# Two gated cross-attention layers, each followed by a mixture-of-experts block

A Trainium2 kernel in raw Bass, and a series of changes to it. Each change is traced through the code, then its result is given.

The run has B = 8, INNER = 1024 and E = 8, so H = 16, GROUPS = 4 and STEPS = 32; one Python list, `schedule`, fixes the order in which PE, VectorE, ScalarE and GPSIMD each walk their own streams. Every PSUM fill has a bank and a fill number from `plan`, and `bank_full` and `bank_read` counts order the filling engine against the draining engine. `add_units` emits the "up" chunks of a unit, then one list from `between`, then the "down" of the unit before it, then one more list, so each unit offers two slots; units 0-7, 8-15, 16-24 and 25-33 are the four expert passes, and the layer-3 passes begin with the shared expert, index 8. Before the "up" chunks of a pass (n, p), PE waits for VectorE's step ("xT", n, p). VectorE drains each "down" bank into `x`, scaled by `wts` for a routed expert. VectorE's step ("xbias", 0) waits for the "rows" loads, prepares the output bias in `x` and fills the gate `gA` that every "y0" update reads.

## The inputs

The reference program's inputs, by name, type and shape:

~~~text
x: float32 [8, 128, 128]
ctx_1024: float32 [8, 120, 128]
g_xattn: float32 [2]
g_ffn: float32 [2]
L0_xattn_ln_gamma: float32 [128]
L0_xattn_ln_beta: float32 [128]
L0_xattn_w_q: float32 [128, 1024]
L0_xattn_w_kv: float32 [128, 2048]
L0_xattn_w_out: float32 [1024, 128]
L0_xattn_b_out: float32 [128]
L0_xattn_gate: float32 [1]
L0_ffn_gate_w: float32 [128, 8]
L0_ffn_gate_b: float32 [8]
L0_ffn_w1: float32 [8, 128, 256]
L0_ffn_b1: float32 [8, 256]
L0_ffn_w2: float32 [8, 256, 128]
L0_ffn_b2: float32 [8, 128]
L1_xattn_Wq: float32 [128, 128]
L1_xattn_bq: float32 [128]
L1_xattn_Wk: float32 [128, 128]
L1_xattn_bk: float32 [128]
L1_xattn_Wv: float32 [128, 128]
L1_xattn_bv: float32 [128]
L1_ffn_Wr1: float32 [128, 32]
L1_ffn_br1: float32 [32]
L1_ffn_Wr2: float32 [32, 8]
L1_ffn_br2: float32 [8]
L1_ffn_Ws1: float32 [128, 512]
L1_ffn_bs1: float32 [512]
L1_ffn_Ws2: float32 [512, 128]
L1_ffn_bs2: float32 [128]
L1_ffn_We1: float32 [8, 128, 512]
L1_ffn_be1: float32 [8, 512]
L1_ffn_We2: float32 [8, 512, 128]
L1_ffn_be2: float32 [8, 128]
~~~

## The kernel

This version passes the check below. Parts that the changes do not touch are left out, as marked.

~~~python
import concourse.bass as bass
from concourse import mybir
from contextlib import ExitStack
F32 = mybir.dt.float32
F32R = mybir.dt.float32r
U32 = mybir.dt.uint32
ALU = mybir.AluOpType
ACT = mybir.ActivationFunctionType
AX = mybir.AxisListType.X
BANKS = 8
EPS = 1e-5
CUR=[None]; REC=[]
def _m(nc,dst,l,r,**k):
    REC.extend([CUR[0]]); return nc.tensor.matmul(dst,l,r,**k)
def _t(nc,*a,**k):
    REC.append(CUR[0]); return nc.tensor.transpose(*a,**k)
def flamingo_kernel(nc: bass.Bass, t, out: bass.AP):
    B, TOK, C = t["x"].shape
    SK = t["ctx_1024"].shape[1]
    INNER = t["L0_xattn_w_q"].shape[1]
    DH = 64
    H = INNER // DH
    CH = INNER // 128
    N = B * TOK
    HALF = N // 2
    HB = B // 2
    KHALF = HB * SK
    SCALE0 = float(DH) ** -0.5
    SCALE1 = float(C) ** -0.5
    E = t["L0_ffn_w1"].shape[0]
    HID0 = t["L0_ffn_w1"].shape[2]
    HC0 = HID0 // 128
    HID1 = t["L1_ffn_We1"].shape[2]
    HC1 = HID1 // 128
    R1 = t["L1_ffn_Wr1"].shape[1]
    HG = 4
    GROUPS = H // HG
    STEPS = B * GROUPS
    LT, LPV, LY = 3, 4, 7
    X0, X0N = "x", "x normed"
    schedule = []
    def expert_units(n, p):
        count = E if n == 1 else E + 1
        return [(n, p, (e if n == 1 else (e - 1) % count)) for e in range(count)]
    def route_items(n, p):
        return [("logits", n, p), ("top", n, p), ("weights", n, p), ("wT", n, p), ("b2", n, p)]
    def norm_items(n, p):
        return [("stats", n, p), ("xhat", n, p), ("xT", n, p)]
    units = expert_units(1, 0) + expert_units(1, 1) + expert_units(3, 0) + expert_units(3, 1)
    unit_at = {unit: u for u, unit in enumerate(units)}
    chunks_of = {1: HC0, 3: HC1}
    def add_units(mine, between):
        rest = list(between)
        def some():
            if rest:
                schedule.extend(rest.pop(0))
        for n, p, e in mine:
            u = unit_at[(n, p, e)]
            schedule.extend(("up", n, p, e, c) for c in range(chunks_of[n]))
            some()
            if u:
                schedule.append(("down", *units[u - 1]))
            some()
        return rest
    def one_by_one(items):
        return [[item] for item in items]
    schedule += [("ctxT", 0), ("split", "w_v", 0), ("split", "w_v", 1), ("ctxT", 1)]
    schedule += [("v0", 0, 0), ("v0", 0, 1), ("stats", X0, 0), ("v0", 1, 0), ("v0", 1, 1)]
    schedule += [("split", "w_k", 0), ("xhat", X0, 0), ("stats", X0, 1), ("v0", 2, 0), ("v0", 2, 1)]
    schedule += [("stats", X0N, 0), ("split", "w_k", 1), ("xhat", X0, 1), ("v0", 3, 0), ("v0", 3, 1)]
    schedule += [("cols",), ("xhat", X0N, 0), ("stats", X0N, 1), ("v0", 4, 0), ("v0", 4, 1)]
    schedule += [("split", "w_q", 0), ("xhat", X0N, 1), ("split", "w_q", 1)]
    schedule += [("v0", b, p) for b in range(5, B) for p in range(2)]
    for c in range(CH):
        schedule += [("k0", c, p) for p in range(2)]
        schedule += {3: [("xT", 0, 0)], 4: [("xT", 0, 1)], 5: [("xbias", 0)]}.get(c, [])
    for c in range(CH):
        schedule += [("q0", c, p) for p in range(2)]
        if c == CH - 2:
            schedule.append(("attend", 0))
    beside = norm_items(1, 0) + route_items(1, 0)
    first_done = HB * GROUPS - 1 + LY + 1
    tail = expert_units(1, 0)[:3]
    for i in range(1, STEPS + LY):
        schedule.append(("attend", i))
        if i in (6, 8, 10, 12):
            schedule.append(("split", "w1", (i - 6) // 2))
        if i >= first_done and beside:
            schedule.append(beside.pop(0))
        if i > STEPS and i % 2 == 0:
            add_units([tail.pop(0)], [])
    n_tail = 3 - len(tail)
    rest = add_units(expert_units(1, 0)[n_tail:], one_by_one(
        norm_items(1, 1) + route_items(1, 1) + [("k1", 0), ("v1", 0), ("k1", 1), ("v1", 1)]))
    attend1 = {p: norm_items(2, p) + [("q1", p), ("s1", p), ("pT1", p), ("o1", p)] for p in range(2)}
    into_ff1 = {p: norm_items(3, p) + [("xbias", 3, p), ("r1", p)] + route_items(3, p) for p in range(2)}
    splits = [("split", "we1", e) for e in [E, *range(E)]]
    chain = rest + [[], []] + one_by_one(attend1[0] + into_ff1[0])
    rest = add_units(expert_units(1, 1), [splits[k:k + 1] + items for k, items in enumerate(chain)])
    rest = add_units(expert_units(3, 0), rest + one_by_one(attend1[1] + into_ff1[1]))
    add_units(expert_units(3, 1), rest)
    schedule.append(("down", *units[-1]))
    def by_scalar(item):
        if item[0] == "v0":
            return item[2] == 1 or item[1] <= 4
        return item[2] == 1
    fill_at = {}
    fills_of_bank = [0] * BANKS
    def plan(key, bank):
        fill_at[key] = (bank, fills_of_bank[bank])
        fills_of_bank[bank] += 1
    FILLS = ("ctxT", "cols", "v0", "k0", "xT", "q0", "logits", "wT", "b2", "k1", "v1", "q1", "s1", "pT1", "o1",
             "r1", "up")
    turn = 0
    for item in schedule:
        if item[0] in FILLS:
            plan(item, turn % 6)
            turn += 1
        elif item[0] == "down":
            plan(item, 6 + unit_at[item[1:]] % 2)
        elif item[0] == "attend":
            i = item[1]
            if i < STEPS:
                plan(("s0", i), i % 2)
            if 0 <= i - LT < STEPS:
                plan(("pT0", i - LT), 2 + i % 2)
            if 0 <= i - LPV < STEPS and (i - LPV) % 2:
                plan(("o0", i - LPV), 4 + (i - LPV) // 2 % 2)
            if 0 <= i - LY < STEPS and (i - LY) % GROUPS == GROUPS - 1:
                plan(("y0", (i - LY) // GROUPS), 6 + (i - LY) // GROUPS % 2)
    with ExitStack() as ctx:
        def sb(name, shape, dt=F32):
            return ctx.enter_context(nc.sbuf_tensor(f"{name}_sb", shape, dt))
        def sem(name):
            return ctx.enter_context(nc.semaphore(name))
        bank = [ctx.enter_context(nc.psum_tensor(f"bank{i}", [128, 512], F32)) for i in range(BANKS)]
        bank_full = [sem(f"bank_full{i}") for i in range(BANKS)]
        bank_read = [sem(f"bank_read{i}") for i in range(BANKS)]
        def ps(key):
            return bank[fill_at[key][0]]
        def full(key):
            return bank_full[fill_at[key][0]]
        def read(key):
            return bank_read[fill_at[key][0]]
        def wait_full(eng, key):
            b, n = fill_at[key]
            eng.wait_ge(bank_full[b], n + 1)
        def wait_read(eng, key):
            b, n = fill_at[key]
            eng.wait_ge(bank_read[b], n + 1)
        def open_bank(eng, key):
            b, n = fill_at[key]
            if n:
                eng.wait_ge(bank_read[b], n)
            return bank[b]
# ... lines 156 to 174 left out
        ROW_G = ROW_BS1 + HC1
        ROWS = ROW_G + 5
# ... lines 177 to 206 left out
        with ExitStack() as turn1:
            def sb1(name, shape, dt=F32):
                return turn1.enter_context(nc.sbuf_tensor(f"{name}_sb", shape, dt))
# ... lines 210 to 222 left out
        with ExitStack() as turn1:
            qT = sb1("qT", [128, CH, N])
            kT = sb1("kT", [128, CH, B * SK])
            v0 = sb1("v0", [SK, B, H, DH])
        we1 = sb("we1", [C, E + 1, HID1])
        we1_hi, we1_lo = sb("we1_hi", [C, E + 1, HID1], F32R), sb("we1_lo", [C, E + 1, HID1], F32R)
        hT = sb("hT", [128, 2, HC1, HALF])
        q1T = sb("q1T", [C, N])
        k1T = sb("k1T", [C, B * SK])
        v1 = sb("v1", [SK, B, C])
        p1 = sb("p1", [128, B, SK])
        pT1 = sb("pT1", [SK, B, 128])
        r1T = sb("r1T", [R1, N])
        oT = w_kv[:, :].rearrange("p (r c q) -> p r c q", r=2, q=128)
        pT0_in_w_q = w_q[0:SK, :].rearrange("p (r h q) -> p r h q", r=2, q=128)
        pT0 = [pT0_own[:, 0], pT0_own[:, 1], pT0_in_w_q[:, 0], pT0_in_w_q[:, 1]]
        split_turn = {0: 0, 1: 2, 3: 4}
        parts = {
            "w_v": (w_kv[:, INNER:], w_v_hi[:], w_v_lo[:]),
            "w_k": (w_kv[:, 0:INNER], w_k_hi[:], w_k_lo[:]),
            "w_q": (w_q[:], w_q_hi[:], w_q_lo[:]),
            "w1": tuple(w[:].rearrange("p e h -> p (e h)") for w in (w1, w1_hi, w1_lo)),
            "we1": tuple(w[:].rearrange("p e h -> p (e h)") for w in (we1, we1_hi, we1_lo)),
        }
        loaded = {}
        for name in ("ctx", "x", "w_v", "w_k", "w_q", "w_out", "cols", "w1", "w2", "we1", "we2", "wqkv1",
                     "router", "rows", "gates"):
            loaded[name] = sem(f"loaded_{name}")
        zeroed = sem("zeroed")
        ident_ready = sem("ident_ready")
        consts_ready = sem("consts_ready")
        exps0_ready = sem("exps0_ready")
        recip_ready = sem("recip_ready")
        tanh_ready = sem("tanh_ready")
        dve_chain = sem("dve_chain")
        act_chain = sem("act_chain")
        pool_chain = sem("pool_chain")
        var_ready = sem("var_ready")
        rstd_ready = sem("rstd_ready")
        xhat_ready = sem("xhat_ready")
        probs_ready = sem("probs_ready")
# ... lines 264 to 271 left out
        router_exp = sem("router_exp")
        weights_ready = sem("weights_ready")
        stored = sem("stored")
        def half_of(p):
            return slice(HB * p, HB * (p + 1))
        def bcast_rows(src, rows):
            return src.rearrange("(a n) -> a n", a=1).partition_broadcast(rows)
        block = ctx.enter_context(nc.Block())
        LOAD_COUNT = {"cols": 8, "rows": 5, "gates": 3, "router": 5, "wqkv1": 3, "we1": 2, "we2": 2}
        def wait_loaded(eng, name):
            eng.wait_ge(loaded[name], 16 * LOAD_COUNT.get(name, 1))
        row = lambda v: v.rearrange("(a n) -> a n", a=1)
        @block.sync
        def _(sp):
            def load(dst, src, name):
                sp.dma_start(dst, src).then_inc(loaded[name], 16)
            load(ctx_tok[:], t["ctx_1024"].rearrange("b s c -> s b c"), "ctx")
            load(x[:], t["x"].rearrange("b s c -> s b c"), "x")
            load(w_kv[:, INNER:], t["L0_xattn_w_kv"][:, INNER:], "w_v")
            load(w_kv[:, 0:INNER], t["L0_xattn_w_kv"][:, 0:INNER], "w_k")
            load(w_q[:], t["L0_xattn_w_q"], "w_q")
            sp.wait_ge(zeroed, 1)
            load(col_rows[ROW_B1:ROW_BE1, :], t["L0_ffn_b1"].rearrange("e (k p) -> (e k) p", p=128), "cols")
            load(col_rows[ROW_BE1:ROW_BS1, :], t["L1_ffn_be1"].rearrange("e (k p) -> (e k) p", p=128), "cols")
            load(col_rows[ROW_BS1:ROW_G, :], t["L1_ffn_bs1"].rearrange("(k p) -> k p", p=128), "cols")
            load(col_rows[GAMMA:GAMMA + 1, :], row(t["L0_xattn_ln_gamma"]), "cols")
            load(col_rows[BETA:BETA + 1, :], row(t["L0_xattn_ln_beta"]), "cols")
            load(col_rows[BQ:BQ + 1, :], row(t["L1_xattn_bq"]), "cols")
            load(col_rows[BK:BK + 1, :], row(t["L1_xattn_bk"]), "cols")
            load(col_rows[BR1:BR1 + 1, 0:R1], row(t["L1_ffn_br1"]), "cols")
            load(gates[:, 0:2], bcast_rows(t["g_xattn"], 128), "gates")
            load(gates[:, 2:4], bcast_rows(t["g_ffn"], 128), "gates")
            load(gates[:, 4:5], bcast_rows(t["L0_xattn_gate"], 128), "gates")
            load(w_out[:], t["L0_xattn_w_out"].rearrange("(k p) c -> p k c", p=128), "w_out")
            load(w1[:], t["L0_ffn_w1"].rearrange("e c h -> c e h"), "w1")
            load(w2[:], t["L0_ffn_w2"].rearrange("e (k p) c -> p e k c", p=128), "w2")
            load(we2[:, 0:E], t["L1_ffn_We2"].rearrange("e (k p) c -> p e k c", p=128), "we2")
            load(we2[:, E], t["L1_ffn_Ws2"].rearrange("(k p) c -> p k c", p=128), "we2")
            wait_full(sp, ("s0", STEPS - 1))
            wait_full(sp, ("o0", STEPS - 1))
            load(we1[:, 0:E, :], t["L1_ffn_We1"].rearrange("e c h -> c e h"), "we1")
            load(we1[:, E, :], t["L1_ffn_Ws1"], "we1")
            wait_read(sp, ("down", *expert_units(3, 0)[-1]))
            sp.dma_start(out[0:HB].rearrange("b s c -> s b c"), x[:, 0:HB, :]).then_inc(stored, 16)
            for i in range(HB):
                sp.wait_ge(x_ready, i + 1)
                sp.dma_start(out[HB + i], x[:, HB + i, :]).then_inc(stored, 16)
            sp.wait_ge(stored, 16 * (1 + HB))
        @block.gpsimd
        def _(pool):
            nc.gpsimd.memset(col_rows[:], 0.0).then_inc(zeroed, 1)
            nc.gpsimd.memset(ident[:], 0.0).then_inc(pool_chain, 1)
            pool.wait_ge(pool_chain, 1)
            nc.gpsimd.affine_select(out=ident[:], in_=ident[:], compare_op=ALU.not_equal, fill=1.0,
                                    base=0, pattern=[[-1, 128]], channel_multiplier=1).then_inc(ident_ready, 1)
            nc.gpsimd.memset(minus_half[:], -0.5).then_inc(consts_ready, 1)
            for e in range(E):
                nc.gpsimd.memset(iota_e[:, e:e + 1], float(e)).then_inc(consts_ready, 1)
            pool.wait_ge(consts_ready, E + 1)
            def load(dst, src, name):
                pool.dma_start(dst, src).then_inc(loaded[name], 16)
            late = [
                (b_out_row[:], bcast_rows(t["L0_xattn_b_out"], 128), "rows"),
                (bv_row[:], bcast_rows(t["L1_xattn_bv"], SK), "rows"),
                (bs2_row[:], bcast_rows(t["L1_ffn_bs2"], 128), "rows"),
                (gate_b_row[:], bcast_rows(t["L0_ffn_gate_b"], 128), "rows"),
                (br2_row[:], bcast_rows(t["L1_ffn_br2"], 128), "rows"),
                (gate_w[:], t["L0_ffn_gate_w"], "router"),
                (wr1[:], t["L1_ffn_Wr1"], "router"),
                (wr2[:], t["L1_ffn_Wr2"], "router"),
                (b2_0[:], t["L0_ffn_b2"], "router"),
                (b2_1[:], t["L1_ffn_be2"], "router"),
                (wqkv1[:, 0], t["L1_xattn_Wq"], "wqkv1"),
                (wqkv1[:, 1], t["L1_xattn_Wk"], "wqkv1"),
                (wqkv1[:, 2], t["L1_xattn_Wv"], "wqkv1"),
            ]
            norms = splits = 0
            for item in schedule:
                if item[0] == "split":
                    splits += 1
                    if item[1] != "w_v":
                        raw, hi, lo = parts[item[1]]
                        at = slice(512 * item[2], 512 * (item[2] + 1))
                        pool.wait_ge(hi_ready, splits)
                        nc.gpsimd.tensor_tensor(lo[:, at], raw[:, at], hi[:, at].bitcast(F32), ALU.subtract) \
                            .then_inc(lo_ready_pool, 1)
                elif item[0] == "attend" and 0 <= item[1] - 1 < STEPS:
                    j = item[1] - 1
                    pool.wait_ge(recip_ready, j + 1)
                    nc.gpsimd.tensor_tensor(p0[:, j % 4], p0[:, j % 4], recip0[:, j % 2, :].unsqueeze(2)
                                            .broadcast_to([128, HG, SK]), ALU.mult).then_inc(probs_ready, 1)
                elif item[0] == "stats":
                    p = item[2]
                    bs = slice(HB * p, HB * (p + 1))
                    norms += 1
                    pool.wait_ge(var_ready, norms)
                    nc.gpsimd.tensor_tensor(rstd[:, bs], veps[:, bs], minus_half[:, bs], ALU.pow) \
                        .then_inc(rstd_ready, 1)
                    if norms == 4:
                        for dst, src, name in late:
                            load(dst, src, name)
        @block.scalar
        def _(act):
            def copy_out(key, dst, src):
                wait_full(act, key)
                nc.scalar.copy(dst, src).then_inc(read(key), 1)
            shifted = 0
            gates_done = False
            for item in schedule:
                kind = item[0]
                if kind == "split":
                    name, i = item[1:]
                    raw, hi, lo = parts[name]
                    at = slice(512 * i, 512 * (i + 1))
                    wait_loaded(act, name)
                    nc.scalar.copy(hi[:, at], raw[:, at]).then_inc(hi_ready, 1)
                elif kind == "v0" and by_scalar(item):
                    _, b, p = item
                    copy_out(item, v0[:, b, H // 2 * p:H // 2 * (p + 1), 0:DH],
                             ps(item)[0:SK, :].rearrange("p (h d) -> p h d", d=DH))
                elif kind == "k0" and item[2] == 1:
                    if not gates_done:
                        gates_done = True
                        wait_loaded(act, "gates")
                        nc.scalar.activation(tanhs[:], gates[:], ACT.Tanh).then_inc(tanh_ready, 1)
# ... lines 397 to 418 left out
                elif kind == "logits":
                    bs = half_of(item[2])
                    shifted += 1
                    act.wait_ge(router_in, shifted)
                    nc.scalar.activation(probs[:, bs], logits[:, bs], ACT.Exp).then_inc(router_exp, 1)
                elif kind == "top" and item[1] == 3:
                    bs = half_of(item[2])
# ... lines 426 to 436 left out
                elif kind == "r1":
                    p = item[1]
                    wait_full(act, item)
                    nc.scalar.activation(r1T[:, HALF * p:HALF * (p + 1)], ps(item)[0:R1, :], ACT.Relu,
                                         bias=cols[0:R1, BR1:BR1 + 1]).then_inc(read(item), 1)
                elif kind == "up":
                    _, n, p, e, c = item
# ... lines 444 to 451 left out
                    nc.scalar.activation(hT[:, u % 2, c, :], ps(item)[:, :], ACT.Relu if n == 1 else ACT.Silu,
                                         bias=cols[:, col:col + 1]).then_inc(read(item), 1)
        @block.vector
        def _(dve):
            chain = [0]
            def link(ins):
                chain[0] += 1
                ins.then_inc(dve_chain, 1)
                dve.wait_ge(dve_chain, chain[0])
            def copy_out(key, dst, src):
                wait_full(dve, key)
                nc.vector.tensor_copy(dst, src).then_inc(read(key), 1)
            def split_two(raw, hi, lo, signal):
                link(nc.vector.tensor_copy(hi, raw))
                nc.vector.tensor_tensor(lo, raw, hi.bitcast(F32), ALU.subtract).then_inc(signal, 1)
            def attend(i):
# ... lines 468 to 476 left out
                j = i - 1
                if 0 <= j < STEPS:
                    dve.wait_ge(exps0_ready, j + 1)
                    link(nc.vector.tensor_reduce(sum0[:, j % 2, :], p0[:, j % 4], AX, ALU.add))
                    if j >= 2:
                        dve.wait_ge(probs_ready, j - 1)
                    nc.vector.reciprocal(recip0[:, j % 2, :], sum0[:, j % 2, :]).then_inc(recip_ready, 1)
                j = i - LY
                if 0 <= j < STEPS and j % GROUPS == GROUPS - 1:
                    b = j // GROUPS
                    key = ("y0", b)
                    wait_full(dve, key)
                    nc.vector.scalar_tensor_tensor(out=x[:, b, :], in0=ps(key)[:, 0:C], scalar=gA[:, 0:1],
                                                   in1=x[:, b, :], op0=ALU.mult, op1=ALU.add) \
                        .then_inc(read(key), 1)
                    wait_read(dve, key)
            norms = 0
            exps = 0
            probs1 = 0
            splits = 0
            for item in schedule:
                kind = item[0]
                if kind == "ctxT":
                    at = slice(KHALF * item[1], KHALF * (item[1] + 1))
                    copy_out(item, ctxT[:, at], ps(item)[:, 0:KHALF])
                    wait_read(dve, item)
                    split_two(ctxT[:, at], ctxT_hi[:, at], ctxT_lo[:, at], ctx_split)
                    if item[1] == 1:
                        wait_loaded(dve, "x")
                elif kind == "split":
                    splits += 1
                    if item[1] == "w_v":
                        raw, hi, lo = parts[item[1]]
                        at = slice(512 * item[2], 512 * (item[2] + 1))
                        dve.wait_ge(hi_ready, splits)
                        nc.vector.tensor_tensor(lo[:, at], raw[:, at], hi[:, at].bitcast(F32), ALU.subtract) \
                            .then_inc(lo_ready_dve, 1)
                elif kind == "cols":
                    copy_out(item, cols[:], ps(item)[:, 0:ROWS])
                elif kind == "v0" and not by_scalar(item):
                    _, b, p = item
                    copy_out(item, v0[:, b, H // 2 * p:H // 2 * (p + 1), 0:DH],
                             ps(item)[0:SK, :].rearrange("p (h d) -> p h d", d=DH))
                elif kind == "k0" and item[2] == 0:
                    copy_out(item, kT[:, item[1], 0:KHALF], ps(item)[:, 0:KHALF])
                elif kind == "q0" and item[2] == 0:
                    copy_out(item, qT[:, item[1], 0:HALF], ps(item)[:, :])
                elif kind == "stats":
# ... lines 525 to 534 left out
                elif kind == "xhat":
                    _, n, p = item
                    src = xhat if n == X0N else x
                    norms += 1
                    dve.wait_ge(rstd_ready, norms)
                    for b in range(HB * p, HB * (p + 1)):
                        last = nc.vector.tensor_scalar(xhat[:, b, :], src[:, b, :], mv[:, b, 0:1],
# ... lines 542 to 546 left out
                elif kind == "xT":
# ... lines 548 to 550 left out
                    if n == 0:
                        wait_read(dve, ("cols",))
                        nc.vector.tensor_scalar(dst, ps(item)[:, :], cols[:, GAMMA:GAMMA + 1],
                                                cols[:, BETA:BETA + 1], ALU.mult, ALU.add).then_inc(read(item), 1)
                    else:
                        nc.vector.tensor_copy(dst, ps(item)[:, :]).then_inc(read(item), 1)
# ... lines 557 to 573 left out
                elif kind == "logits":
# ... lines 575 to 578 left out
                    wait_full(dve, item)
                    nc.vector.tensor_tensor(logits[:, bs], lg, bias, ALU.add).then_inc(read(item), 1)
                    wait_read(dve, item)
                    link(nc.vector.tensor_reduce(small[:, bs], logits[:, bs], AX, ALU.max))
# ... lines 583 to 585 left out
                elif kind == "top":
# ... lines 587 to 600 left out
                    if n == 3:
                        nc.vector.tensor_tensor(small2[:, bs], top[:, bs, 1], top[:, bs, 0], ALU.subtract) \
                            .then_inc(router_in, 1)
                elif kind == "weights":
                    _, n, p = item
                    bs = half_of(p)
# ... lines 607 to 611 left out
                    link(last)
                    if n == 3:
                        exps += 1
                        dve.wait_ge(router_exp, exps)
                        link(nc.vector.tensor_scalar(small2[:, bs], small[:, bs], 1.0, None, ALU.add))
                        link(nc.vector.reciprocal(topw[:, bs, 0], small2[:, bs]))
                        link(nc.vector.tensor_tensor(topw[:, bs, 1], topw[:, bs, 0], small[:, bs], ALU.mult))
                    tw = topw if n == 3 else top
                    for k in range(2):
                        last = nc.vector.tensor_tensor(hot[:, k, bs], hot[:, k, bs],
                                                       tw[:, bs, k:k + 1].broadcast_to([128, HB, E]), ALU.mult)
                    link(last)
                    link(nc.vector.tensor_tensor(wts[:, bs], hot[:, 0, bs], hot[:, 1, bs], ALU.add))
                    gate = tanhs[:, 2:3] if n == 1 else tanhs[:, 3:4]
                    nc.vector.tensor_scalar(wts[:, bs], wts[:, bs], gate, None, ALU.mult).then_inc(weights_ready, 1)
                elif kind == "wT":
                    p = item[2]
                    copy_out(item, wtsT[:, HALF * p:HALF * (p + 1)], ps(item)[0:E, :])
                elif kind == "b2":
                    xs = x[:, half_of(item[2]), :].rearrange("p b c -> p (b c)")
                    wait_full(dve, item)
                    nc.vector.tensor_tensor(xs, ps(item)[:, :], xs, ALU.add).then_inc(read(item), 1)
                    wait_read(dve, item)
                elif kind == "k1":
                    p = item[1]
                    wait_full(dve, item)
                    nc.vector.tensor_scalar(k1T[:, KHALF * p:KHALF * (p + 1)], ps(item)[:, 0:KHALF],
                                            cols[:, BK:BK + 1], None, ALU.add).then_inc(read(item), 1)
                elif kind == "v1":
                    wait_full(dve, item)
                    nc.vector.tensor_tensor(v1[:, half_of(item[1]), :],
                                            ps(item)[0:SK, :].rearrange("p (b c) -> p b c", c=C),
                                            bv_row[:].unsqueeze(1).broadcast_to([SK, HB, C]), ALU.add) \
                        .then_inc(read(item), 1)
                elif kind == "q1":
                    p = item[1]
                    wait_full(dve, item)
                    nc.vector.tensor_scalar(q1T[:, HALF * p:HALF * (p + 1)], ps(item)[:, :],
                                            cols[:, BQ:BQ + 1], None, ALU.add).then_inc(read(item), 1)
                elif kind == "s1":
                    bs = half_of(item[1])
                    s = ps(item)[:, 0:KHALF].rearrange("p (b k) -> p b k", b=HB)
# ... lines 654 to 684 left out
        def _(pe):
            def attend(i):
# ... lines 687 to 726 left out
                if 0 <= m < STEPS and m % GROUPS == GROUPS - 1:
# ... lines 728 to 730 left out
                    if b == 0:
                        wait_loaded(pe, "w_out")
                    wait_read(pe, ("o0", m))
                    wait_read(pe, ("o0", m - 2))
# ... lines 735 to 738 left out
            seen = set()
            def first(name):
                if name not in seen:
                    seen.add(name)
                    wait_loaded(pe, name)
            def product(dst, lhsT, rhs, cols_l, cols_r):
                (lh, ll), (rh, rl) = lhsT, rhs
                _m(nc, dst, lh[:, cols_l], rl[:, cols_r], start=True, stop=False)
                _m(nc, dst, lh[:, cols_l], rh[:, cols_r], start=False, stop=False)
                return _m(nc, dst, ll[:, cols_l], rh[:, cols_r], start=False, stop=True)
            ctx_parts = (ctxT_hi, ctxT_lo)
            xn_parts = (xnT_hi, xnT_lo)
            xhats = weight_sets = 0
            probs1 = 0
            pe.wait_ge(ident_ready, 1)
            for item in schedule:
                kind = item[0]
                CUR[0]=item
                key = item
                if kind == "attend":
                    attend(item[1])
                    continue
                if item not in fill_at:
                    continue
                dst = open_bank(pe, item)
                if kind == "ctxT":
                    first("ctx")
                    for i in range(HB):
                        last = _t(nc, dst[:, SK * i:SK * (i + 1)], ctx_tok[:, HB * item[1] + i, :],
                                                   ident[0:SK, 0:SK])
                elif kind == "cols":
                    first("cols")
                    last = _t(nc, dst[:, 0:ROWS], col_rows[:], ident[0:ROWS, 0:ROWS])
                elif kind == "v0":
                    _, b, p = item
                    first("w_v")
                    wait_read(pe, ("ctxT", b // HB))
                    if b < 2:
                        last = _m(nc, dst[0:SK, :], ctxT[:, SK * b:SK * (b + 1)],
                                                w_kv[:, INNER + 512 * p:INNER + 512 * (p + 1)],
                                                start=True, stop=True)
                    else:
                        pe.wait_ge(lo_ready_dve, p + 1)
                        pe.wait_ge(ctx_split, b // HB + 1)
                        last = product(dst[0:SK, :], ctx_parts, parts["w_v"][1:], slice(SK * b, SK * (b + 1)),
                                       slice(512 * p, 512 * (p + 1)))
                elif kind == "k0":
                    _, c, p = item
                    first("w_k")
                    pe.wait_ge(lo_ready_pool, c // 4 + 1)
                    last = product(dst[:, 0:KHALF], parts["w_k"][1:], ctx_parts, slice(128 * c, 128 * (c + 1)),
                                   slice(KHALF * p, KHALF * (p + 1)))
                elif kind == "xT":
# ... lines 792 to 803 left out
                elif kind == "logits":
                    _, n, p = item
                    first("router")
                    wait_read(pe, ("xT", n, p) if n == 1 else ("r1", p))
                    src, w = (xnT, gate_w) if n == 1 else (r1T, wr2)
                    for i in range(HB):
# ... lines 810 to 812 left out
                elif kind == "wT":
                    p = item[2]
                    weight_sets += 1
                    pe.wait_ge(weights_ready, weight_sets)
                    for i in range(HB):
                        last = _t(nc, dst[0:E, 128 * i:128 * (i + 1)], wts[:, HB * p + i, :], ident[:])
                elif kind == "b2":
                    _, n, p = item
                    wait_read(pe, ("wT", n, p))
                    for i in range(HB):
                        b = HB * p + i
# ... lines 824 to 836 left out
                elif kind == "q1":
                    p = item[1]
                    wait_read(pe, ("xT", 2, p))
                    last = _m(nc, dst[:, :], wqkv1[:, 0, :], xnT[:, HALF * p:HALF * (p + 1)],
                                            start=True, stop=True)
                elif kind == "s1":
                    p = item[1]
                    wait_read(pe, ("q1", p))
                    wait_read(pe, ("k1", p))
                    for i in range(HB):
                        b = HB * p + i
# ... lines 848 to 855 left out
                elif kind == "o1":
                    p = item[1]
                    wait_read(pe, ("pT1", p))
                    wait_read(pe, ("v1", p))
                    for i in range(HB):
                        b = HB * p + i
                        last = _m(nc, dst[:, C * i:C * (i + 1)], pT1[:, b, :], v1[:, b, :],
                                                start=True, stop=True)
                elif kind == "r1":
                    p = item[1]
                    first("router")
                    wait_read(pe, ("xT", 3, p))
                    last = _m(nc, dst[0:R1, :], wr1[:], xnT[:, HALF * p:HALF * (p + 1)],
                                            start=True, stop=True)
# ... lines 870 to 893 left out
_OUT = ((8, 128, 128), "float32")
def kernel(**inputs):
# ... lines 896 to 901 left out
    for name, value in inputs.items():
        a = _np.ascontiguousarray(value)
        arrays[f"in_{name}"] = a
        tensors[name] = nc.dram_tensor(f"in_{name}", a.shape, _mybir.dt.from_np(a.dtype),
                                       kind="ExternalInput").ap()
    out = nc.dram_tensor("out_0", _OUT[0], _mybir.dt.from_np(_np.dtype(_OUT[1])), kind="ExternalOutput").ap()
# ... lines 908 to 911 left out
~~~

## The check

Each version is built for the chip and then run in the instruction-level simulator with its race detector on. The run must end, and the outputs must be finite and agree with the reference within bounds. A version can fail by a data race (a PSUM bank conflict among them), a semaphore race, a deadlock, NaN or inf, wrong values, a read of memory that it has not written, or a refusal by the build. The simulator fills memory that was never written with NaN and refuses most reads of bytes that still belong to an earlier tile.

## Change 1, to the kernel above

~~~diff
--- before.py
+++ after.py
@@ -36,6 +36,7 @@
     HG = 4
     GROUPS = H // HG
     STEPS = B * GROUPS
+    G2, G3 = ("xhat",), ("xhat", "weights")
     LT, LPV, LY = 3, 4, 7
     X0, X0N = "x", "x normed"
     schedule = []
@@ -73,20 +74,22 @@
     schedule += [("v0", b, p) for b in range(5, B) for p in range(2)]
     for c in range(CH):
         schedule += [("k0", c, p) for p in range(2)]
-        schedule += {3: [("xT", 0, 0)], 4: [("xT", 0, 1)], 5: [("xbias", 0)]}.get(c, [])
+        schedule += {3: [("xT", 0, 0)], 4: [("xT", 0, 1)]}.get(c, [])
     for c in range(CH):
         schedule += [("q0", c, p) for p in range(2)]
         if c == CH - 2:
             schedule.append(("attend", 0))
-    beside = norm_items(1, 0) + route_items(1, 0)
+    spaced = {k: item for k, item in zip((0, 1, 3, 5, 6, 8, 10, 11), norm_items(1, 0) + route_items(1, 0))}
     first_done = HB * GROUPS - 1 + LY + 1
     tail = expert_units(1, 0)[:3]
     for i in range(1, STEPS + LY):
         schedule.append(("attend", i))
+        if i == 2:
+            schedule.append(("xbias", 0))
         if i in (6, 8, 10, 12):
             schedule.append(("split", "w1", (i - 6) // 2))
-        if i >= first_done and beside:
-            schedule.append(beside.pop(0))
+        if i - first_done in spaced:
+            schedule.append(spaced[i - first_done])
         if i > STEPS and i % 2 == 0:
             add_units([tail.pop(0)], [])
     n_tail = 3 - len(tail)
@@ -355,11 +358,16 @@
                         pool.wait_ge(hi_ready, splits)
                         nc.gpsimd.tensor_tensor(lo[:, at], raw[:, at], hi[:, at].bitcast(F32), ALU.subtract) \
                             .then_inc(lo_ready_pool, 1)
+                    if item == ("split", "w_q", 1):
+                        for load_args in late[:5]:
+                            load(*load_args)
                 elif item[0] == "attend" and 0 <= item[1] - 1 < STEPS:
                     j = item[1] - 1
                     pool.wait_ge(recip_ready, j + 1)
                     nc.gpsimd.tensor_tensor(p0[:, j % 4], p0[:, j % 4], recip0[:, j % 2, :].unsqueeze(2)
                                             .broadcast_to([128, HG, SK]), ALU.mult).then_inc(probs_ready, 1)
+                    if 8 <= j < len(late) + 3:
+                        load(*late[j - 3])
                 elif item[0] == "stats":
                     p = item[2]
                     bs = slice(HB * p, HB * (p + 1))
@@ -367,9 +375,6 @@
                     pool.wait_ge(var_ready, norms)
                     nc.gpsimd.tensor_tensor(rstd[:, bs], veps[:, bs], minus_half[:, bs], ALU.pow) \
                         .then_inc(rstd_ready, 1)
-                    if norms == 4:
-                        for dst, src, name in late:
-                            load(dst, src, name)
         @block.scalar
         def _(act):
             def copy_out(key, dst, src):
@@ -494,6 +499,7 @@
             exps = 0
             probs1 = 0
             splits = 0
+            weight_sets = 0
             for item in schedule:
                 kind = item[0]
                 if kind == "ctxT":
@@ -624,6 +630,8 @@
                     link(nc.vector.tensor_tensor(wts[:, bs], hot[:, 0, bs], hot[:, 1, bs], ALU.add))
                     gate = tanhs[:, 2:3] if n == 1 else tanhs[:, 3:4]
                     nc.vector.tensor_scalar(wts[:, bs], wts[:, bs], gate, None, ALU.mult).then_inc(weights_ready, 1)
+                    weight_sets += 1
+                    dve.wait_ge(weights_ready, weight_sets)
                 elif kind == "wT":
                     p = item[2]
                     copy_out(item, wtsT[:, HALF * p:HALF * (p + 1)], ps(item)[0:E, :])
~~~

The change spaces the first router items across the attention steps, moves ("xbias", 0) to step 2, splits the `late` loads into two groups and adds a VectorE wait on `weights_ready`. Two things are to be checked: whether the two groups together issue every entry of `late` exactly once, and whether ("xbias", 0) updates `x` before the first "y0" result is added to it.

`late` has 13 entries. After ("split", "w_q", 1), which `schedule` holds once and ahead of every "attend", GPSIMD issues `late[:5]`, the five "rows" loads. `if 8 <= j < len(late) + 3` holds for j = 8 to 15, so `load(*late[j - 3])` takes entries 5 to 12: five "router" and three "wqkv1". Each entry goes out once, giving 80, 80 and 48, the counts that `wait_loaded` asks for. The last "router" load is in step 13, and ("logits", 1, 0) comes at step 23 + 5 = 28.

("xbias", 0) follows ("attend", 2). The first "y0" update has j = i - 7 = 3, so it runs in step 10. Both are VectorE work, and the Trainium skill's page on PSUM calls that queue strict FIFO. The `link` waits of steps 3 to 9 also wait for instructions issued after ("xbias", 0), so its writes precede the update.

The added wait asks for `weight_sets`, the number of increments already issued. ("weights", 1, 0) is at step 31, ahead of the first "down" at step 36.

Verdict: it passes the check.

Result: the version passed the check.

## Change 2, to the kernel above

~~~diff
--- before.py
+++ after.py
@@ -360,6 +360,8 @@
                     pool.wait_ge(recip_ready, j + 1)
                     nc.gpsimd.tensor_tensor(p0[:, j % 4], p0[:, j % 4], recip0[:, j % 2, :].unsqueeze(2)
                                             .broadcast_to([128, HG, SK]), ALU.mult).then_inc(probs_ready, 1)
+                    if 8 <= j < len(late) + 3:
+                        load(*late[j - 3])
                 elif item[0] == "stats":
                     p = item[2]
                     bs = slice(HB * p, HB * (p + 1))
@@ -367,9 +369,6 @@
                     pool.wait_ge(var_ready, norms)
                     nc.gpsimd.tensor_tensor(rstd[:, bs], veps[:, bs], minus_half[:, bs], ALU.pow) \
                         .then_inc(rstd_ready, 1)
-                    if norms == 4:
-                        for dst, src, name in late:
-                            load(dst, src, name)
         @block.scalar
         def _(act):
             def copy_out(key, dst, src):
~~~

The change removes the loop that issued the `late` loads at the fourth norm and issues loads from `late` one per attention step on the GPSIMD queue instead. Two things are to be checked: whether `loaded["rows"]` reaches the count that `wait_loaded` demands, and whether the "router" loads are issued before ("logits", 1, 0) needs `gate_w`.

All "rows" loads are entries 0 to 4 of `late`. The new condition admits j = 8 to 15, and `late[j - 3]` is then entries 5 to 12. With the `norms == 4` loop gone, no line issues entries 0 to 4. `wait_loaded` demands 16 × 5 = 80 for "rows", and the semaphore receives 0.

The "router" entries 5 to 9 belong to j = 8 to 12, steps 9 to 13, while ("logits", 1, 0) is appended at step 26. That order would suffice, but each load stands behind `pool.wait_ge(recip_ready, j + 1)`, so the first needs nine reciprocals.

VectorE meets ("xbias", 0) between ("k0", 5, 1) and ("k0", 6, 0), and waits there for "rows". ("k0", 6, 0) is turn 33, the sixth fill of bank 3, and stays unread. ("q0", 1, 0) is turn 39, the same bank, so PE's `open_bank` waits for that sixth read. PE never reaches ("attend", 0), VectorE never makes a reciprocal, and GPSIMD stands at j = 0. All engines are parked.

Verdict: it deadlocks.

Result: the version deadlocked.

~~~text
DeadlockException: Deadlock detected!
simulate(): machine quiescent with 29 timeline(s) still parked — deadlock:
  core 0 I-124: parked on SemWait { wait: SyncWait { sync_type: semaphore, id: 135, ant_name: Some("recip_ready"), wait_mode: sem_ge_imm, wait_value: Some(1), wait_reg: None }, receive_overhead_ns: 35 }
  core 0 I-126: parked on DeviceAcquire { device: Engine { engine: Pool, component: WAIT_STAGE }, role: OTHER, parts: DeviceParts { mask: 65535, mode: 0 } }
  core 0 I-128: parked on DeviceAcquire { device: Engine { engine: Pool, component: WAIT_STAGE }, role: OTHER, parts: DeviceParts { mask: 65535, mode: 0 } }
  core 0 I-130: parked on DeviceAcquire { device: Engine { engine: Pool, component: WAIT_STAGE }, role: OTHER, parts: DeviceParts { mask: 65535, mode: 0 } }
[cut]
~~~

## Change 3, on top of change 1

~~~diff
--- before.py
+++ after.py
@@ -36,7 +36,8 @@
     HG = 4
     GROUPS = H // HG
     STEPS = B * GROUPS
-    G2, G3 = ("xhat",), ("xhat", "weights")
+    G2, G3 = ("xhat", "s1"), ("xhat", "weights")
+    TAILS = (32, 34, 36)
     LT, LPV, LY = 3, 4, 7
     X0, X0N = "x", "x normed"
     schedule = []
@@ -79,17 +80,15 @@
         schedule += [("q0", c, p) for p in range(2)]
         if c == CH - 2:
             schedule.append(("attend", 0))
-    spaced = {k: item for k, item in zip((0, 1, 3, 5, 6, 8, 10, 11), norm_items(1, 0) + route_items(1, 0))}
+    beside = norm_items(1, 0) + route_items(1, 0)
     first_done = HB * GROUPS - 1 + LY + 1
     tail = expert_units(1, 0)[:3]
     for i in range(1, STEPS + LY):
         schedule.append(("attend", i))
-        if i == 2:
-            schedule.append(("xbias", 0))
         if i in (6, 8, 10, 12):
             schedule.append(("split", "w1", (i - 6) // 2))
-        if i - first_done in spaced:
-            schedule.append(spaced[i - first_done])
+        if i >= first_done and beside:
+            schedule.append(beside.pop(0))
         if i > STEPS and i % 2 == 0:
             add_units([tail.pop(0)], [])
     n_tail = 3 - len(tail)
@@ -105,7 +104,7 @@
     schedule.append(("down", *units[-1]))
     def by_scalar(item):
         if item[0] == "v0":
-            return item[2] == 1 or item[1] <= 4
+            return True
         return item[2] == 1
     fill_at = {}
     fills_of_bank = [0] * BANKS
@@ -248,7 +247,7 @@
             "we1": tuple(w[:].rearrange("p e h -> p (e h)") for w in (we1, we1_hi, we1_lo)),
         }
         loaded = {}
-        for name in ("ctx", "x", "w_v", "w_k", "w_q", "w_out", "cols", "w1", "w2", "we1", "we2", "wqkv1",
+        for name in ("ctx_0", "ctx_1", "x", "w_v", "w_k", "w_q", "w_out", "cols", "w1", "w2", "we1", "we2", "wqkv1",
                      "router", "rows", "gates"):
             loaded[name] = sem(f"loaded_{name}")
         zeroed = sem("zeroed")
@@ -288,9 +287,10 @@
         def _(sp):
             def load(dst, src, name):
                 sp.dma_start(dst, src).then_inc(loaded[name], 16)
-            load(ctx_tok[:], t["ctx_1024"].rearrange("b s c -> s b c"), "ctx")
+            load(ctx_tok[:, 0:HB], t["ctx_1024"][0:HB].rearrange("b s c -> s b c"), "ctx_0")
+            load(w_kv[:, INNER:], t["L0_xattn_w_kv"][:, INNER:], "w_v")
+            load(ctx_tok[:, HB:B], t["ctx_1024"][HB:B].rearrange("b s c -> s b c"), "ctx_1")
             load(x[:], t["x"].rearrange("b s c -> s b c"), "x")
-            load(w_kv[:, INNER:], t["L0_xattn_w_kv"][:, INNER:], "w_v")
             load(w_kv[:, 0:INNER], t["L0_xattn_w_kv"][:, 0:INNER], "w_k")
             load(w_q[:], t["L0_xattn_w_q"], "w_q")
             sp.wait_ge(zeroed, 1)
@@ -770,7 +770,7 @@
                     continue
                 dst = open_bank(pe, item)
                 if kind == "ctxT":
-                    first("ctx")
+                    first(f"ctx_{item[1]}")
                     for i in range(HB):
                         last = _t(nc, dst[:, SK * i:SK * (i + 1)], ctx_tok[:, HB * item[1] + i, :],
                                                    ident[0:SK, 0:SK])
~~~

The change returns the first router items to consecutive attention steps, deletes the step-2 append, gives all v0 copies to ScalarE, and splits the context load into two with separate semaphores. Two things are to be checked: whether `loaded_ctx_0` and `loaded_ctx_1` cover the `ctx_tok` slices that each "ctxT" item transposes, and whether `schedule` holds ("xbias", 0) ahead of the first "y0" update of `x`.

SyncE loads `ctx_tok[:, 0:HB]` under "ctx_0" and `ctx_tok[:, HB:B]` under "ctx_1". Neither name is in `LOAD_COUNT`, so each wait asks for 16, one whole load. ("ctxT", p) calls `first(f"ctx_{item[1]}")` and transposes `ctx_tok[:, HB * item[1] + i, :]` for i = 0 to 3, which is batches 0-3 for p = 0 and 4-7 for p = 1. Each wait covers exactly the slice that is read.

In the version it starts from, the dictionary beside the "k0" items has only keys 3 and 4, both "xT". ("xbias", 0) entered `schedule` through the append under `if i == 2:` alone. The diff deletes that append and leaves the dictionary as it is; the remaining items of this kind are ("xbias", 3, p). No engine therefore runs the step that fills `gA` and prepares the output bias.

In ("attend", 10) VectorE has j = 3 and b = 0. It waits for the "y0" bank, then reads `scalar=gA[:, 0:1]`, bytes that were never written. The missing bias in `x` is a second result of the same deletion, but this read comes before any output.

Verdict: it reads memory that it has not written, or goes out of bounds.

Result: the version read memory that it had not written, or went out of bounds.

~~~text
RuntimeError: Attempt to read data for sbuf tensor gA_sb (id: 34) accessed memory that's uninitialized
~~~

## Change 4, on top of change 1

~~~diff
--- before.py
+++ after.py
@@ -36,7 +36,8 @@
     HG = 4
     GROUPS = H // HG
     STEPS = B * GROUPS
-    G2, G3 = ("xhat",), ("xhat", "weights")
+    G2, G3 = ("xhat", "s1"), ("xhat", "weights")
+    TAILS = (32, 34, 36)
     LT, LPV, LY = 3, 4, 7
     X0, X0N = "x", "x normed"
     schedule = []
@@ -79,7 +80,7 @@
         schedule += [("q0", c, p) for p in range(2)]
         if c == CH - 2:
             schedule.append(("attend", 0))
-    spaced = {k: item for k, item in zip((0, 1, 3, 5, 6, 8, 10, 11), norm_items(1, 0) + route_items(1, 0))}
+    spaced = {k: item for k, item in zip((0, 1, 3, 6, 7, 9, 11, 12), norm_items(1, 0) + route_items(1, 0))}
     first_done = HB * GROUPS - 1 + LY + 1
     tail = expert_units(1, 0)[:3]
     for i in range(1, STEPS + LY):
@@ -90,22 +91,29 @@
             schedule.append(("split", "w1", (i - 6) // 2))
         if i - first_done in spaced:
             schedule.append(spaced[i - first_done])
-        if i > STEPS and i % 2 == 0:
+        if i in TAILS:
             add_units([tail.pop(0)], [])
     n_tail = 3 - len(tail)
+    def with_gaps(items, after):
+        return [part for item in items for part in ([[item], []] if item[0] in after else [[item]])]
     rest = add_units(expert_units(1, 0)[n_tail:], one_by_one(
-        norm_items(1, 1) + route_items(1, 1) + [("k1", 0), ("v1", 0), ("k1", 1), ("v1", 1)]))
-    attend1 = {p: norm_items(2, p) + [("q1", p), ("s1", p), ("pT1", p), ("o1", p)] for p in range(2)}
-    into_ff1 = {p: norm_items(3, p) + [("xbias", 3, p), ("r1", p)] + route_items(3, p) for p in range(2)}
+        [("stats", 1, 1), ("xhat", 1, 1), ("k1", 0), ("xT", 1, 1), ("logits", 1, 1), ("top", 1, 1), ("v1", 0),
+         ("weights", 1, 1), ("k1", 1), ("v1", 1), ("wT", 1, 1), ("b2", 1, 1)]))
+    attend1 = {p: with_gaps(norm_items(2, p) + [("q1", p), ("s1", p), ("pT1", p), ("o1", p)], G2) for p in range(2)}
+    into_ff1 = {p: with_gaps(norm_items(3, p) + [("xbias", 3, p), ("r1", p)] + route_items(3, p), G3)
+                for p in range(2)}
     splits = [("split", "we1", e) for e in [E, *range(E)]]
-    chain = rest + [[], []] + one_by_one(attend1[0] + into_ff1[0])
+    chain = [[], []] + attend1[0] + into_ff1[0]
+    chain = [(rest[k] if k < len(rest) else []) + items for k, items in enumerate(chain)]
     rest = add_units(expert_units(1, 1), [splits[k:k + 1] + items for k, items in enumerate(chain)])
-    rest = add_units(expert_units(3, 0), rest + one_by_one(attend1[1] + into_ff1[1]))
+    chain = [[]] + attend1[1] + into_ff1[1]
+    rest = [(rest[k] if k < len(rest) else []) + items for k, items in enumerate(chain)]
+    rest = add_units(expert_units(3, 0), rest)
     add_units(expert_units(3, 1), rest)
     schedule.append(("down", *units[-1]))
     def by_scalar(item):
         if item[0] == "v0":
-            return item[2] == 1 or item[1] <= 4
+            return True
         return item[2] == 1
     fill_at = {}
     fills_of_bank = [0] * BANKS
@@ -248,7 +256,7 @@
             "we1": tuple(w[:].rearrange("p e h -> p (e h)") for w in (we1, we1_hi, we1_lo)),
         }
         loaded = {}
-        for name in ("ctx", "x", "w_v", "w_k", "w_q", "w_out", "cols", "w1", "w2", "we1", "we2", "wqkv1",
+        for name in ("ctx_0", "ctx_1", "x", "w_v", "w_k", "w_q", "w_out", "cols", "w1", "w2", "we1", "we2", "wqkv1",
                      "router", "rows", "gates"):
             loaded[name] = sem(f"loaded_{name}")
         zeroed = sem("zeroed")
@@ -288,9 +296,10 @@
         def _(sp):
             def load(dst, src, name):
                 sp.dma_start(dst, src).then_inc(loaded[name], 16)
-            load(ctx_tok[:], t["ctx_1024"].rearrange("b s c -> s b c"), "ctx")
+            load(ctx_tok[:, 0:HB], t["ctx_1024"][0:HB].rearrange("b s c -> s b c"), "ctx_0")
+            load(w_kv[:, INNER:], t["L0_xattn_w_kv"][:, INNER:], "w_v")
+            load(ctx_tok[:, HB:B], t["ctx_1024"][HB:B].rearrange("b s c -> s b c"), "ctx_1")
             load(x[:], t["x"].rearrange("b s c -> s b c"), "x")
-            load(w_kv[:, INNER:], t["L0_xattn_w_kv"][:, INNER:], "w_v")
             load(w_kv[:, 0:INNER], t["L0_xattn_w_kv"][:, 0:INNER], "w_k")
             load(w_q[:], t["L0_xattn_w_q"], "w_q")
             sp.wait_ge(zeroed, 1)
@@ -770,7 +779,7 @@
                     continue
                 dst = open_bank(pe, item)
                 if kind == "ctxT":
-                    first("ctx")
+                    first(f"ctx_{item[1]}")
                     for i in range(HB):
                         last = _t(nc, dst[:, SK * i:SK * (i + 1)], ctx_tok[:, HB * item[1] + i, :],
                                                    ident[0:SK, 0:SK])
~~~

The change respaces the router and expert items, merges leftover items with the second-layer chains slot by slot, gives all v0 copies to ScalarE and splits the context load in two. Two things are to be checked: whether the merged lists place each "xT" and "weights" item before the "up" and "down" items that need it, and whether each "ctxT" transpose waits for its half of `ctx_tok`.

("xT", 1, 0) is at step 26 and ("weights", 1, 0) at step 32; the first "up" is later in step 32 and the first "down" in step 34. In the next 10 slots ("xT", 1, 1) takes slot 3 and ("weights", 1, 1) slot 7, both ahead of unit 8. Two lists remain and merge into indices 0 and 1 of a 23-list `chain`. ("xT", 3, 0) has index 2 + 9 + 3 = 14 of 16 slots, ahead of unit 16.

Seven lists remain and merge into a 22-list `chain`. ("weights", 3, 0) takes slot 3, and the first routed "down", unit 17, follows slot 4. ("xT", 3, 1) has index 1 + 9 + 3 = 13 of 18 slots, ahead of unit 25. ("weights", 3, 1), index 18, becomes slot 0 of the last pass, ahead of the "down" of unit 26.

"ctx_0" fills batches 0-3 and "ctx_1" batches 4-7. ("ctxT", p) waits through `first(f"ctx_{item[1]}")` for 16; the Trainium skill's page on DMA states that the full 16 means all data landed.

Verdict: it passes the check.

Result: the version passed the check.

## Change 5, on top of change 4

~~~diff
--- before.py
+++ after.py
@@ -36,8 +36,7 @@
     HG = 4
     GROUPS = H // HG
     STEPS = B * GROUPS
-    G2, G3 = ("xhat", "s1"), ("xhat", "weights")
-    TAILS = (32, 34, 36)
+    G2, G3 = ("xhat",), ("xhat", "weights")
     LT, LPV, LY = 3, 4, 7
     X0, X0N = "x", "x normed"
     schedule = []
@@ -80,7 +79,7 @@
         schedule += [("q0", c, p) for p in range(2)]
         if c == CH - 2:
             schedule.append(("attend", 0))
-    spaced = {k: item for k, item in zip((0, 1, 3, 6, 7, 9, 11, 12), norm_items(1, 0) + route_items(1, 0))}
+    spaced = {k: item for k, item in zip((0, 1, 3, 5, 6, 8, 10, 11), norm_items(1, 0) + route_items(1, 0))}
     first_done = HB * GROUPS - 1 + LY + 1
     tail = expert_units(1, 0)[:3]
     for i in range(1, STEPS + LY):
@@ -91,7 +90,7 @@
             schedule.append(("split", "w1", (i - 6) // 2))
         if i - first_done in spaced:
             schedule.append(spaced[i - first_done])
-        if i in TAILS:
+        if i > STEPS and i % 2 == 0:
             add_units([tail.pop(0)], [])
     n_tail = 3 - len(tail)
     def with_gaps(items, after):
@@ -103,8 +102,7 @@
     into_ff1 = {p: with_gaps(norm_items(3, p) + [("xbias", 3, p), ("r1", p)] + route_items(3, p), G3)
                 for p in range(2)}
     splits = [("split", "we1", e) for e in [E, *range(E)]]
-    chain = [[], []] + attend1[0] + into_ff1[0]
-    chain = [(rest[k] if k < len(rest) else []) + items for k, items in enumerate(chain)]
+    chain = rest + [[], []] + attend1[0] + into_ff1[0]
     rest = add_units(expert_units(1, 1), [splits[k:k + 1] + items for k, items in enumerate(chain)])
     chain = [[]] + attend1[1] + into_ff1[1]
     rest = [(rest[k] if k < len(rest) else []) + items for k, items in enumerate(chain)]
@@ -256,7 +254,7 @@
             "we1": tuple(w[:].rearrange("p e h -> p (e h)") for w in (we1, we1_hi, we1_lo)),
         }
         loaded = {}
-        for name in ("ctx_0", "ctx_1", "x", "w_v", "w_k", "w_q", "w_out", "cols", "w1", "w2", "we1", "we2", "wqkv1",
+        for name in ("ctx", "x", "w_v", "w_k", "w_q", "w_out", "cols", "w1", "w2", "we1", "we2", "wqkv1",
                      "router", "rows", "gates"):
             loaded[name] = sem(f"loaded_{name}")
         zeroed = sem("zeroed")
@@ -296,10 +294,9 @@
         def _(sp):
             def load(dst, src, name):
                 sp.dma_start(dst, src).then_inc(loaded[name], 16)
-            load(ctx_tok[:, 0:HB], t["ctx_1024"][0:HB].rearrange("b s c -> s b c"), "ctx_0")
+            load(ctx_tok[:], t["ctx_1024"].rearrange("b s c -> s b c"), "ctx")
+            load(x[:], t["x"].rearrange("b s c -> s b c"), "x")
             load(w_kv[:, INNER:], t["L0_xattn_w_kv"][:, INNER:], "w_v")
-            load(ctx_tok[:, HB:B], t["ctx_1024"][HB:B].rearrange("b s c -> s b c"), "ctx_1")
-            load(x[:], t["x"].rearrange("b s c -> s b c"), "x")
             load(w_kv[:, 0:INNER], t["L0_xattn_w_kv"][:, 0:INNER], "w_k")
             load(w_q[:], t["L0_xattn_w_q"], "w_q")
             sp.wait_ge(zeroed, 1)
@@ -779,7 +776,7 @@
                     continue
                 dst = open_bank(pe, item)
                 if kind == "ctxT":
-                    first(f"ctx_{item[1]}")
+                    first("ctx")
                     for i in range(HB):
                         last = _t(nc, dst[:, SK * i:SK * (i + 1)], ctx_tok[:, HB * item[1] + i, :],
                                                    ident[0:SK, 0:SK])
~~~

The change restores the single context load and the earlier `spaced` and tail positions, drops the gap after "s1", and puts leftover items in front of the first second-layer chain. Two things are to be checked: whether ("xT", 3, 0) precedes the first "up" of `expert_units(3, 0)`, and whether ("weights", 3, 0) precedes the first "down" that reads its half of `wts`.

The tail units go in at steps 34, 36 and 38, so `n_tail` is 3 and five units give 10 slots to 12 items; `rest` is 2. With no gap after "s1", `attend1[0]` has 8 lists and `into_ff1[0]` has 12, so `chain` is 2 + 2 + 8 + 12 = 24. ("xT", 3, 0) has index 2 + 2 + 8 + 3 = 15, the last of the 16 slots of `expert_units(1, 1)`. The "up" chunks of unit 16 are appended directly after it.

Eight lists remain, and ("weights", 3, 0), index 20, becomes index 4 of the next merged `chain`. Unit 16 is the shared expert, with no column in `wts`. Slot 4 follows the "up" chunks of unit 18, and the "down" of unit 17, expert 0, comes right after that slot. VectorE takes both in this order, and `dve.wait_ge(weights_ready, weight_sets)` with a value of 3 holds it until the write is complete.

The single "ctx" load fills all of `ctx_tok`, and `first("ctx")` waits for its 16 before either transpose.

Verdict: it passes the check.

Result: the version passed the check.
